# A change to a kernel

A Trainium2 kernel in raw Bass. Each change is traced through the code before it is run; then its result is given, and at the end why.

## The inputs

The reference program's inputs, by name, type and shape:

~~~text
x: float32 [4, 256, 128]
ctx_1024: float32 [4, 64, 128]
g_xattn: float32 [2]
g_ffn: float32 [2]
L0_xattn_Wq: float32 [128, 128]
L0_xattn_bq: float32 [128]
L0_xattn_Wk: float32 [128, 128]
L0_xattn_bk: float32 [128]
L0_xattn_Wv: float32 [128, 128]
L0_xattn_bv: float32 [128]
L0_ffn_router_w: float32 [8, 128]
L0_ffn_w1: float32 [8, 256, 128]
L0_ffn_w2: float32 [8, 128, 256]
L1_xattn_Wq: float32 [128, 128]
L1_xattn_bq: float32 [128]
L1_xattn_Wk: float32 [128, 128]
L1_xattn_bk: float32 [128]
L1_xattn_Wv: float32 [128, 128]
L1_xattn_bv: float32 [128]
L1_xattn_Wp: float32 [128, 128]
L1_xattn_bp: float32 [128]
L1_ffn_w_gate: float32 [384, 128]
L1_ffn_w_up: float32 [384, 128]
L1_ffn_w_down: float32 [128, 384]
~~~

## The kernel

This version passes the check below. Parts that the changes do not touch are left out, as marked.

~~~python
import numpy as np
D = 128
BATCH, SEQ, CTX = 4, 256, 64
TOKENS = BATCH * SEQ
HALVES = 2
HT = TOKENS // HALVES
TILES = HT // D
BPH = BATCH // HALVES
TPB = SEQ // D
EXPERTS = 8
FC = 2
HEADS, HD = 16, 8
INTER = 384
IC = INTER // D
# ... lines 15 to 28 left out
ROW = {"bv0": 0, "bq1": 128, "bk1": 256, "bv1": 384, "bp1": 512, "g": 640}
ROW_COLS = 644
G_XATTN0, G_XATTN1, G_FFN0, G_FFN1 = 0, 1, 2, 3
def build(nc, x, packa, packb, rows, experts, lpbq, gates, out):
# ... lines 33 to 39 left out
    X = mybir.AxisListType.X
    ctx = ExitStack()
    with ctx:
        def sb(name, shape, dt=f32):
            return ctx.enter_context(nc.sbuf_tensor(name, shape, dt))
        def sem(name):
            return ctx.enter_context(nc.semaphore(name))
        bank = [ctx.enter_context(nc.psum_tensor(f"bank{i}", [128, 512], f32)) for i in range(8)]
        stream = sb("stream", [128, 3, TOKENS])
        xin, x2, x3 = (stream[:, k, :].rearrange("p (t d) -> p t d", d=D) for k in range(3))
# ... lines 50 to 59 left out
        def B(name):
            return pb[:, PB[name]:PB[name] + D]
        def R(name, n=D):
            return row[0:1, ROW[name]:ROW[name] + n]
        ident = sb("ident", [128, 128])
        ones = sb("ones", [128, 256])
        one32 = sb("one32", [128, 32])
# ... lines 67 to 72 stand in the diff
        kT = sb("kT", [128, BATCH * CTX])
        wqk = sb("wqk", [128, BATCH * CTX])
        v0 = sb("v0", [128, HALVES, D])
# ... lines 76 to 81 left out
        NUM, DEN = D, 2 * HEADS
# ... lines 83 to 87 left out
        rstd = sb("rstd", [128, HALVES, TILES])
        shift = sb("shift", [128, HALVES, TILES])
        xn = sb("xn", [128, 8, D])
        xT = sb("xT", [128, TOKENS])
# ... lines 92 to 113 left out
        NB = 4
# ... lines 115 to 121 left out
        h_hi, h_lo = buffers(high_parts, 0, NB), buffers(low_parts, 0, NB)
        w_hi, w_lo = buffers(we_hi, 0, EXPERTS), buffers(we_lo, 0, EXPERTS)
        def raw(e):
            return wexp[:, e * 512:(e + 1) * 512]
        ge, hm = buffers(hidden, 0, NB), buffers(hidden, NB, NB)
        yT = xT
        y0 = sb("y0", [128, TOKENS])
        qe, qn, qmax, inv, qeT, ao, aoT = [], [], [], [], [], [], []
        q_exp, q_soft = sb("q_exp", [128, TOKENS]), sb("q_soft", [128, TOKENS])
        gate_rows = (q_exp, q_soft)
# ... lines 132 to 141 left out
        late_rows = [t[:, :, :].rearrange("p t d -> p (t d)") for t in (xn, x4)]
# ... lines 143 to 147 left out
        wT = sb("wT", [128, 3 * IC, D])
        wT_hi = sb("wT_hi", [128, 3 * IC, D], f32r)
        wT_lo = sb("wT_lo", [128, 3 * IC, D], f32r)
# ... lines 151 to 185 left out
        x_in = [sem(f"x_in{h}") for h in range(HALVES)]
        exp_in = [sem(f"exp_in{k}") for k in range(2)]
        pa_in, pb_in, row_in, lpbq_in, out_done = map(
            sem, ("pa_in", "pb_in", "row_in", "lpbq_in", "out_done"))
        const_ready, const_late, number_ready, pool_step = map(
            sem, ("const_ready", "const_late", "number_ready", "pool_step"))
        dve_step, zero_ready, ident_ready = map(sem, ("dve_step", "zero_ready", "ident_ready"))
        kT_mm, kT_ready, v0_mm, v0_ready, g_mm, tg_ready = map(
            sem, ("kT_mm", "kT_ready", "v0_mm", "v0_ready", "g_mm", "tg_ready"))
        wqk_mm, wqk_ready, kv1_mm, k1_ready, k1_soft = map(
            sem, ("wqk_mm", "wqk_ready", "kv1_mm", "k1_ready", "k1_soft"))
        kv_mm, kv_raw_ready, kv_ready = map(sem, ("kv_mm", "kv_raw_ready", "kv_ready"))
        var_ready, rstd_ready, xn_ready, xT_mm, xT_ready = map(
            sem, ("var_ready", "rstd_ready", "xn_ready", "xT_mm", "xT_ready"))
        s_mm, s_sub, shift_ready, xn_act, pr_ready, prT_mm, prT_ready, pv_mm = map(
            sem, ("s_mm", "s_sub", "shift_ready", "xn_act", "pr_ready", "prT_mm", "prT_ready", "pv_mm"))
        xhi_ready, xlo_ready, rw_ready, lg_mm, lg_read, dm_ready, ex_ready = map(
            sem, ("xhi_ready", "xlo_ready", "rw_ready", "lg_mm", "lg_read", "dm_ready", "ex_ready"))
# ... lines 204 to 213 stand in the diff
        yT_ready, yN_mm, x3_ready = map(sem, ("yT_ready", "yN_mm", "x3_ready"))
        q_mm, q_sub, qe_ready, qeT_mm, qeT_ready, inv_ready, qn_ready = map(
            sem, ("q_mm", "q_sub", "qe_ready", "qeT_mm", "qeT_ready", "inv_ready", "qn_ready"))
        nd_mm, ao_ready, aoT_mm, aoT_ready, proj_mm, x4_ready = map(
            sem, ("nd_mm", "ao_ready", "aoT_mm", "aoT_ready", "proj_mm", "x4_ready"))
        x4T_mm, x4T_ready, wb_scale, wb_ready, wT_mm, wT_ready, wT_split = map(
            sem, ("x4T_mm", "x4T_ready", "wb_scale", "wb_ready", "wT_mm", "wT_ready", "wT_split"))
        amax_ready = {k: sem(f"amax_ready_{k}") for k in STG}
        gmax_ready = {k: sem(f"gmax_ready_{k}") for k in STG}
        mul_ready = {k: sem(f"mul_ready_{k}") for k in STG}
        xmax_mm, xmax_ready = map(sem, ("xmax_mm", "xmax_ready"))
        nx_ready, xq_ready, gu_mm, gu_ready, n3_ready = map(
# ... lines 226 to 250 stand in the diff
            return t[:, h * HT:(h + 1) * HT]
        def tiles(t, h):
            return t[:, h * TILES:(h + 1) * TILES, :]
        def by_head(t):
            return t[:, :].rearrange("p (a c) -> p a c", c=HD)
        block = ctx.enter_context(nc.Block())
        @block.sync
        def _(sp):
            xv = x.rearrange("b (t p) d -> p (b t) d", p=128)
            sp.dma_start(xin[:, 0:TILES, :], xv[:, 0:TILES, :]).then_inc(x_in[0], 16)
            sp.dma_start(pa[:, :], packa).then_inc(pa_in, 16)
            sp.dma_start(xin[:, TILES:, :], xv[:, TILES:, :]).then_inc(x_in[1], 16)
            sp.dma_start(pb[:, :], packb).then_inc(pb_in, 16)
            for k in range(2):
# ... lines 265 to 285 stand in the diff
            sp.wait_ge(out_done, 16 * HALVES)
        @block.gpsimd
        def _(pool):
# ... lines 289 to 293 left out
            def link(ins):
                pool.wait_ge(pool_step, step(ins))
            def rstd_of(n):
                pool.wait_ge(var_ready, n)
                h = (n - 1) % HALVES
                pool.tensor_tensor(rstd[:, h, :], var[:, h, :], neg_half[:, :], ALU.pow).then_inc(rstd_ready, 1)
# ... lines 300 to 326 left out
            for e in range(4, EXPERTS):
                low_weights(e)
            for b in range(BATCH):
# ... lines 330 to 339 stand in the diff
            for k in range(BPH):
                pool.wait_ge(kv_raw_ready, k + 1)
                for h in range(HALVES):
                    b = h * BPH + k
                    pool.tensor_tensor(kv[:, b, 0:D], kv_raw[:, k, h, 0:D],
                                       head_mask[:, :, :].rearrange("p a b -> p (a b)"), ALU.mult)
# ... lines 346 to 356 stand in the diff
                    pool.wait_ge(inv_ready, h * BPH + t // TPB + 1)
                    last = pool.tensor_tensor(by_head(qn[h])[:, t * HEADS:(t + 1) * HEADS, :],
                                              by_head(qe[h])[:, t * HEADS:(t + 1) * HEADS, :],
                                              r[:, t, :].unsqueeze(2).broadcast_to([128, HEADS, HD]), ALU.mult)
# ... lines 361 to 369 left out
        def _(act):
            def evac(dst, src, ready, n, done):
                act.wait_ge(ready, n)
                act.activation(dst, src, ACT.Copy).then_inc(done, 1)
            def normalise(src, n):
# ... lines 375 to 381 stand in the diff
                last.then_inc(xn_act, 1)
            def high_weights(e):
                cols = slice(0, 512 if split(e) else 256)
                act.wait_ge(exp_in[2 * e // EXPERTS], 16)
                act.activation(w_hi[e][:, cols], raw(e)[:, cols], ACT.Copy).then_inc(we_high, 1)
            act.dma_start(row[:, :], rows).then_inc(row_in, 16)
# ... lines 388 to 391 left out
            act.activation(wqk[:, :], bank[5][:, 0:256], ACT.Copy).then_inc(wqk_ready, 1)
# ... lines 393 to 411 left out
            normalise(x2, 3)
            prob_columns(1)
            act.wait_ge(k1_soft, 1)
# ... lines 415 to 433 stand in the diff
            def gate_columns(h):
# ... lines 435 to 441 stand in the diff
                k = slice(IC * c, IC * c + IC)
                act.activation(wT_hi[:, k, :], src, ACT.Copy)
# ... lines 444 to 458 stand in the diff
            gelu(6)
            gelu(7)
            first_expert(1)
            gate_columns(1)
            gelu(8)
# ... lines 464 to 486 stand in the diff
                evac(qeT[h], bank[4 + h][:, :], qeT_mm, h + 1, qeT_ready)
            for h in range(HALVES):
                evac(aoT[h], bank[4 + h][:, :], aoT_mm, h + 1, aoT_ready)
# ... lines 490 to 495 left out
            for h in range(HALVES):
                act.wait_ge(xT_mm, 7 + h)
                act.activation(half(nx, h), bank[6 + h][:, :], ACT.Copy, scale=mul["x"][:, :]).then_inc(xq_ready, 1)
# ... lines 499 to 503 left out
            for c in range(IC):
                act.activation(ng[:, c, :], gq[:, c, :], ACT.Copy, scale=mul["g"][:, :]).then_inc(ng_ready, 1)
# ... lines 506 to 509 left out
                if c > 0:
                    act.wait_ge(sg_ready, c + 1)
                    act.activation(sq[:, c, :], sg[:, c, :], ACT.Copy, scale=SIG_STEPS).then_inc(sq_ready, 1)
# ... lines 513 to 517 left out
            for c in range(1, IC):
                act.activation(n3[:, c, :], pg[:, c, :], ACT.Copy, scale=mul["p"][:, :]).then_inc(n3_ready, 1)
            act.wait_ge(mul_ready["o"], 1)
            for n in range(1, IC * HALVES):
# ... lines 522 to 524 left out
                if h == 1:
                    act.wait_ge(n4_ready, n)
                    act.activation(half(o_hi[:, c, :], h), half(n4[:, c, :], h), ACT.Copy).then_inc(ohi_ready, 1)
        @block.vector
        def _(dve):
# ... lines 530 to 534 left out
            def link(ins):
                dve.wait_ge(dve_step, step(ins))
            dve.memset(zero16[:, :], 0.0).then_inc(zero_ready, 1)
            step(dve.memset(ident[:, :], 0.0))
            link(dve.memset(one32[:, :], 1.0))
            link(dve.tensor_tensor_scan(col32[:, :], one32[:, :], one32[:, :], 0.0, ALU.add, ALU.mult))
            link(dve.transpose(prow32[:, :], col32[:, :]))
# ... lines 542 to 547 stand in the diff
                dve.wait_ge(dve_step, m)
                for t in range(TILES):
                    m = step(dve.bn_aggr(mv[:, h, t, :], stats[:, h, t, :]))
                dve.wait_ge(dve_step, m)
                dve.tensor_scalar(var[:, h, :], mv[:, h, :, 1], LN_EPS, None, ALU.add).then_inc(var_ready, 1)
            def rstd_of(n):
# ... lines 554 to 568 left out
                dve.scalar_tensor_tensor(out=rstd[:, h, :], in0=rs_q[:, :], scalar=5.0 * RS * RS, in1=y1_,
                                         op0=ALU.add, op1=ALU.mult).then_inc(rstd_ready, 1)
            def normalise(src, n):
                h = (n - 1) % HALVES
                dve.wait_ge(rstd_ready, n)
                dve.scalar_tensor_tensor(out=shift[:, h, :], in0=mv[:, h, :, 0], scalar=-1.0,
                                         in1=rstd[:, h, :], op0=ALU.mult, op1=ALU.mult).then_inc(shift_ready, 1)
                if n > 2:
                    dve.wait_ge(xT_mm, n - 2)
                for t in range(DVE_TILES[n]):
                    last = dve.tensor_scalar(xn[:, h * TILES + t, :], src[:, h * TILES + t, :],
                                             mv[:, h, t, 0:1], rstd[:, h, t:t + 1], ALU.subtract, ALU.mult)
                last.then_inc(xn_ready, 1)
# ... lines 582 to 585 left out
            def weight_scales():
                dve.wait_ge(lpbq_in, 16)
                link(dve.tensor_reduce(wb_max[:, :], wq4[:, :, :].rearrange("p c (b k) -> p (c b) k", k=QBLOCK),
                                       X, ALU.max, apply_absolute_value=True))
                link(dve.tensor_scalar(wb_s[:, :], wb_max[:, :], 1.0 / WQMAX, QMIN_SCALE, ALU.mult, ALU.max))
                step(dve.reciprocal(wb_r[:, :], wb_s[:, :]))
            def weight_rounds():
                dve.wait_ge(dve_step, steps[0])
                dve.tensor_tensor(wb_n[:, :, :], blocks(wq4), over_block(wb_r), ALU.mult).then_inc(wb_scale, 1)
# ... lines 595 to 662 left out
            def keys_less_max():
                dve.wait_ge(k1_ready, 1)
                link(dve.tensor_reduce(k1max[:, :], keys_by_head(k1), X, ALU.max))
                dve.tensor_tensor(keys_by_head(k1), keys_by_head(k1),
                                  k1max[:, :].unsqueeze(2).broadcast_to(kwide), ALU.subtract).then_inc(k1_soft, 1)
# ... lines 668 to 670 left out
            def keys_softmax(n):
                dve.wait_ge(dve_step, n)
                link(dve.reciprocal(k1max[:, :], k1sum[:, :]))
                dve.tensor_tensor(keys_by_head(k1), keys_by_head(k1e),
                                  k1max[:, :].unsqueeze(2).broadcast_to(kwide), ALU.mult).then_inc(k1_soft, 1)
# ... lines 676 to 699 left out
            top_values(0)
            normalise(x2, 4)
            gates_of(0, top_places(0))
# ... lines 703 to 726 stand in the diff
                if k == 0:
                    dve.wait_ge(y0_ready, h + 1)
                    dve.tensor_tensor(half(y0, h), half(y0, h), half(late_rows[0], h), ALU.mult).then_inc(late_gated, 1)
                else:
                    dve.wait_ge(y_done, GATED)
                    dve.tensor_tensor(half(y1, h), bank[h][:, :], half(late_rows[1], h), ALU.mult)\
                        .then_inc(late_gated, 1)
            def late_sum(h):
# ... lines 735 to 763 stand in the diff
                                         scalar=tg[:, G_FFN0:G_FFN0 + 1],
                                         in1=tiles(x2, h).rearrange("p t d -> p (t d)"),
# ... lines 766 to 775 stand in the diff
            def sums_inverted(h):
                for k in range(BPH):
                    dve.wait_ge(nd_mm, h * BPH + k + 1)
                    dve.reciprocal(inv[h][:, k * TPB:(k + 1) * TPB, :, :].rearrange("p t k a -> p t (k a)"),
                                   nd(h, k)[:, :, NUM:]).then_inc(inv_ready, 1)
            def attention(h):
                for t in range(TILES):
                    k = t // TPB
                    dve.wait_ge(inv_ready, h * BPH + k + 1)
# ... lines 785 to 789 left out
            def add_q(h, n):
                dve.wait_ge(dve_step, n)
                dve.wait_ge(qn_ready, h + 1)
                dve.tensor_tensor(ao[h], ao[h], qn[h][:, :], ALU.add).then_inc(ao_ready, 1)
            def add_linear_attention(h):
                dve.wait_ge(proj_mm, h + 1)
                dve.scalar_tensor_tensor(out=tiles(x4, h).rearrange("p t d -> p (t d)"), in0=bank[2 + h][:, :],
                                         scalar=tg[:, G_XATTN1:G_XATTN1 + 1],
                                         in1=tiles(x3, h).rearrange("p t d -> p (t d)"),
# ... lines 799 to 810 stand in the diff
            sums_inverted(1)
            add_q(1, attention(1))
            add_linear_attention(0)
            statistics(x4, 0)
            add_linear_attention(1)
            normalise(x4, 7)
            def tokens_max(column, t):
# ... lines 818 to 828 stand in the diff
            def max_over(k, n):
                dve.wait_ge(dve_step, steps[0])
                dve.tensor_reduce(amax1[k][:, :], amax[k][:, 0:n], X, ALU.max).then_inc(amax_ready[k], 1)
# ... lines 832 to 856 left out
            dve.tensor_reduce(xmax[:, :], bank[3][0:1, 0:128], X, ALU.max).then_inc(xmax_ready, 1)
# ... lines 858 to 947 left out
            for h in range(HALVES):
                dve.wait_ge(dn_mm, h + 1)
                dve.scalar_tensor_tensor(out=half(res, h), in0=bank[6 + h][:, :], scalar=tscale[:, :],
                                         in1=half(x4T, h), op0=ALU.mult, op1=ALU.add).then_inc(res_ready, 1)
        @block.tensor
        def _(pe):
            mm = pe.matmul
# ... lines 955 to 961 stand in the diff
                return last
            def normalised(dst, n):
# ... lines 964 to 970 stand in the diff
                    last = transposes(dst, xn, h, range(DVE_TILES[n], TILES))
                last.then_inc(xT_mm, 1)
            def three(dst, whi, wlo, xh, xl, start, stop, low_ready=None):
                mm(dst, whi, xh, start=start, stop=False)
                mm(dst, wlo, xh, start=False, stop=False)
                if low_ready:
                    pe.wait_ge(*low_ready)
                return mm(dst, whi, xl, start=False, stop=stop)
            def bias_rows(dst, k):
                for part in (row_hi, row_lo):
                    mm(dst[:, :], ones_r[:, :], part[:, k, :].unsqueeze(1).broadcast_to([1, TILES, D]),
                       start=(part is row_hi), stop=False)
# ... lines 983 to 992 left out
            def score_products(h):
                s = bank[h][:, 0:TILES * CTX]
                pe.wait_ge(xT_ready, h + 1)
# ... lines 996 to 1001 left out
            def prob_columns(h):
                pe.wait_ge(pr_ready, h + 1)
                for k in range(TPB):
                    at = (1 - h) * 256 + k * D
# ... lines 1006 to 1020 left out
            mm(bank[0][:, 0:256], A("wkT", D), A("ctxT", 256), start=True, stop=True).then_inc(kT_mm, 1)
            keep_warm(7, 5)
            pe.wait_ge(kT_ready, 1)
            mm(bank[5][:, 0:256], A("wq", D), kT[:, :], start=True, stop=True).then_inc(wqk_mm, 1)
            keep_warm(7, 6)
            pe.wait_ge(ident_ready, 4)
# ... lines 1027 to 1029 left out
            mm(bank[2][:, 0:4], ones[0:1, 0:128], R("g", 4), start=True, stop=True).then_inc(g_mm, 1)
# ... lines 1031 to 1044 left out
            context_rows(bank[2][:, 0:256], B("wkT"), R("bk1")).then_inc(kv1_mm, 1)
            context_rows(bank[2][:, 256:512], B("wvT"), R("bv1")).then_inc(kv1_mm, 1)
            keep_warm(6, 6)
            prob_columns(1)
# ... lines 1049 to 1057 stand in the diff
                    if n == 0:
                        pe.wait_ge(xhi_ready, h + 1)
                        pe.wait_ge(we_split, e + 1)
                        if p >= NB:
                            pe.wait_ge(gelu_done, p - NB + 1)
                        mm(out_, w_hi[e][:, k], half(xhi, h), start=True, stop=False)
                    elif n == 1:
                        mm(out_, w_lo[e][:, k], half(xhi, h), start=False, stop=False)
# ... lines 1066 to 1073 stand in the diff
                    k = slice(h * HT + t * D, h * HT + (t + 1) * D)
                    at = t * EXPERTS
                    last = three(bank[2 + h][:, at:at + EXPERTS], xhi[:, k], xlo[:, k], rw_hi[:, :], rw_lo[:, :],
                                 True, True)
                    if t < TILES - 1:
# ... lines 1079 to 1116 stand in the diff
            def experts_to_tokens(h):
                pe.wait_ge(yT_ready, h + 1)
                for t in range(TILES):
                    last = pe.transpose(bank[4 + h][:, t * D:(t + 1) * D], half(yT, h)[:, t * D:(t + 1) * D],
                                        ident[:, :])
                last.then_inc(yN_mm, 1)
            def gate_columns(h):
                pe.wait_ge(lg_read, h + 1)
                pe.wait_ge(gate_ready, h + 1)
                for t in range(TILES):
                    last = pe.transpose(bank[2 + h][0:EXPERTS, t * D:(t + 1) * D], gate_[:, h * TILES + t, :],
                                        ident[:, :])
                last.then_inc(gateT_mm, 1)
            pe.wait_ge(exp_in[0], 16)
            first_pair(0)
# ... lines 1132 to 1148 stand in the diff
            y_first(6)
# ... lines 1150 to 1163 stand in the diff
                    rows_ = slice(k * CTX, (k + 1) * CTX)
                    for h in range(HALVES):
                        last = mm(bank[2 + k][:, h * (D + 1):(h + 1) * (D + 1)], k1[rows_, h, :], v1[rows_, h, :],
                                  start=True, stop=True)
# ... lines 1168 to 1197 stand in the diff
                    at = (t % TPB) * (NUM + DEN)
                    last = mm(nd_bank(h, t // TPB)[:, at:at + NUM + DEN], qeT[h][:, t * D:(t + 1) * D],
                              kv[:, h * BPH + t // TPB, :], start=True, stop=True)
# ... lines 1201 to 1222 left out
            pe.transpose(bank[3][0:1, 0:128], amax1["x"][:, 0:1], ident[:, :]).then_inc(xmax_mm, 1)
# ... lines 1224 to 1228 left out
            pe.wait_ge(wT_split, IC)
# ... lines 1230 to 1251 left out
def kernel(**inputs):
# ... lines 1253 to 1262 left out
    rows = np.concatenate([a["L0_xattn_bv"], a["L1_xattn_bq"], a["L1_xattn_bk"], a["L1_xattn_bv"],
# ... lines 1264 to 1276 left out
    gates = nc.dram_tensor("gates", (EXPERTS, TOKENS), _mybir.dt.float32).ap()
# ... lines 1278 to 1280 left out
~~~

## The check

Each version is built for the chip and then run in the instruction-level simulator with its race detector on. The run must end, and the outputs must be finite and agree with the reference within bounds. A version can fail by a data race, a semaphore race, a deadlock, NaN or inf, wrong values, a read of memory that it has not written, or a refusal by the build. The simulator fills memory that was never written with NaN and refuses most reads of bytes that still belong to an earlier tile. The race detector takes semaphore waits and drains, with what follows from them, as order. Queue order serves between TensorE's matmuls and transposes, except in the row-tile case below; on another engine it does not order a compute instruction's write after an earlier compute instruction's read, whatever the distance. It also counts as data races, when nothing orders them, two engines on one PSUM bank and 32-partition quadrant, reads included; two matmuls from different row tiles of one tiling mode into one bank and quadrant; and two Pool instructions in which different Q7 cores both read or both write the same 16 partitions, the cores being counted from each operand's start partition. A wait on an engine's compute instruction covers its earlier compute instructions. Most reads of SBUF or PSUM bytes last written under another tensor's name are refused, padding included.

## Change 1, to the kernel above

~~~diff
--- before.py
+++ after.py
@@ -67,6 +67,9 @@
         col32 = sb("col32", [128, 32])
         prow32 = sb("prow32", [128, 32])
         zero16 = sb("zero16", [128, 512], f16)
+        centre = sb("centre", [128, 128])
+        wqc = sb("wqc", [128, D])
+        bq_rows = sb("bq_rows", [128, D])
         head_mask = sb("head_mask", [128, HEADS, HD])
         number = sb("number", [128, EXPERTS])
         neg_half = sb("neg_half", [128, TILES])
@@ -204,10 +207,9 @@
         gate_ready, gateT_mm = map(sem, ("gate_ready", "gateT_mm"))
         gateT_ready = [sem(f"gateT_ready{h}") for h in range(HALVES)]
         gates_out = [sem(f"gates_out{h}") for h in range(HALVES)]
-        third_in = [sem(f"third_in{h}") for h in range(HALVES)]
         late_in = [sem(f"late_in{e}") for e in range(2)]
         pv_read, y0_ready, late_gated = map(sem, ("pv_read", "y0_ready", "late_gated"))
-        rows_in = [sem(f"rows_in{odd}") for odd in range(2)]
+        rows_in = [sem(f"rows_in{k}") for k in range(4)]
         we_high, we_split, z_ready = map(sem, ("we_high", "we_split", "z_ready"))
         gelu_done, gated, hi_done, lo_done, y_done = map(
             sem, ("gelu_done", "gated", "hi_done", "lo_done", "y_done"))
@@ -226,25 +228,36 @@
             sem, ("nx_ready", "xq_ready", "gu_mm", "gu_ready", "n3_ready"))
         ng_ready, sg_ready, sq_ready, nu_ready, n4_ready, ohi_ready, olo_ready = map(
             sem, ("ng_ready", "sg_ready", "sq_ready", "nu_ready", "n4_ready", "ohi_ready", "olo_ready"))
+        centre_ready, wqc_mm, wqc_ready, q_read = map(sem, ("centre_ready", "wqc_mm", "wqc_ready", "q_read"))
+        bias_in = sem("bias_in")
         dn_mm, res_ready, nx_high, ohi_dve, scale_ready = map(
             sem, ("dn_mm", "res_ready", "nx_high", "ohi_dve", "scale_ready"))
         UNITS = EXPERTS * HALVES * FC
         FIRST = HALVES * FC
         LATE = 2
         GATED = LATE * FIRST
-        NATIVE = (0, 1, EXPERTS - 1)
-        ORDER = [0, 1, 4, 5, 2, 3] + list(range(6, UNITS))
+        NATIVE = (0, 1, 2, EXPERTS - 1)
+        LAST = UNITS - 2 * FIRST
+        ORDER = [0, 1, 4, 5, 2, 3] + list(range(6, LAST))
+        ORDER += [LAST + e * FIRST + h * FC + c for h in range(HALVES) for e in range(2) for c in range(FC)]
+        UNIT = [(u // FIRST, (u // FC) % HALVES, u % FC) for u in ORDER]
+        RING = 4
         def split(e):
             return e not in NATIVE
-        def place_of(u):
-            return ORDER.index(u)
-        def split_count(u):
-            return sum(split(k // FIRST) for k in range(u + 1))
-        def slot_user(u):
-            return max((k for k in range(u % NB, u, NB) if split(k // FIRST)), default=None)
-        DVE_TILES = {1: 2, 2: 4, 3: 2, 4: 2, 5: 2, 6: 2, 7: 2, 8: 2}
+        def split_count(p):
+            return sum(split(UNIT[k][0]) for k in range(p + 1))
+        def slot_user(p):
+            return max((k for k in range(p % NB, p, NB) if split(UNIT[k][0])), default=None)
+        def pair_of(p):
+            return (p - GATED) // FC
+        PAIRS = [UNIT[p][:2] for p in range(GATED, UNITS, FC)]
+        def rows_at(k):
+            return half(gate_rows[k % RING // HALVES], k % HALVES)
+        DVE_TILES = {1: 2, 2: 4, 3: 2, 4: 2, 7: 2, 8: 2}
         def by_act(n):
-            return sum(DVE_TILES[k] < TILES for k in range(1, n + 1))
+            return sum(DVE_TILES[k] < TILES for k in DVE_TILES if k <= n)
+        def norms_to(n):
+            return sum(k <= n for k in DVE_TILES)
         def nd_bank(h, k):
             return bank[6 + h] if k == 0 else bank[h]
         def half(t, h):
@@ -265,21 +278,24 @@
                 part = slice(k * EXPERTS * 256, (k + 1) * EXPERTS * 256)
                 sp.dma_start(wexp[:, part], experts[:, part]).then_inc(exp_in[k], 16)
             sp.dma_start(wq4[:, :, :], lpbq).then_inc(lpbq_in, 16)
+            at = ROW["bq1"]
+            sp.dma_start(bq_rows[:, :], rows[0:1, at:at + D].broadcast_to([128, D])).then_inc(bias_in, 16)
             for h in range(HALVES):
                 sp.wait_ge(gateT_ready[h], 1)
                 sp.dma_start(half(gates, h), half(gateT, h)).then_inc(gates_out[h], 16)
                 sp.wait_ge(gates_out[h], 16)
-                sp.dma_start(half(gate_rows[0], h), half(gates, h)[2:3, :].broadcast_to([128, HT]))\
-                    .then_inc(third_in[h], 16)
-            for e in range(3, EXPERTS):
-                if e >= 4:
-                    sp.wait_ge(gated, (e - 3) * HALVES * FC)
-                sp.dma_start(gate_rows[e % 2][:, :], gates[e:e + 1, :].broadcast_to([128, TOKENS]))\
-                    .then_inc(rows_in[e % 2], 16)
-                if e == 3:
-                    for k in range(LATE):
-                        sp.dma_start(late_rows[k], gates[k:k + 1, :].broadcast_to([128, TOKENS]))\
-                            .then_inc(late_in[k], 16)
+                e = PAIRS[h][0]
+                sp.dma_start(rows_at(h), half(gates, h)[e:e + 1, :].broadcast_to([128, HT])).then_inc(rows_in[h], 16)
+            for k in range(HALVES, len(PAIRS)):
+                e, h = PAIRS[k]
+                if k >= RING:
+                    sp.wait_ge(gated, (k - RING + 1) * FC)
+                sp.dma_start(rows_at(k), half(gates, h)[e:e + 1, :].broadcast_to([128, HT]))\
+                    .then_inc(rows_in[k % RING], 16)
+                if k == RING - 1:
+                    for late in range(LATE):
+                        sp.dma_start(late_rows[late], gates[late:late + 1, :].broadcast_to([128, TOKENS]))\
+                            .then_inc(late_in[late], 16)
             for h in range(HALVES):
                 sp.wait_ge(res_ready, h + 1)
                 sp.dma_start(half(out, h), half(res, h)).then_inc(out_done, 16)
@@ -330,10 +346,17 @@
                 pool.tensor_tensor(kv[:, b, D + HEADS:], head_mask[:, :, 0], head_mask[:, :, 0], ALU.mult)
             pool.wait_ge(row_in, 16)
             pool.tensor_tensor(ones_r[:, :], ones[0:1, 0:128], ones[0:1, 0:128], ALU.mult)
-            for k, name in enumerate(("bq1", "bp1")):
+            for k, name in ((1, "bp1"),):
                 link(pool.tensor_tensor(row_hi[:, k, :], R(name), ones[0:1, 0:128], ALU.mult))
                 pool.tensor_tensor(row_lo[:, k, :], R(name), row_hi[:, k, :].bitcast(f32), ALU.subtract)
             pool.drain().then_inc(const_late, 1)
+            def low_columns(c):
+                pool.wait_ge(wT_ready, c + 1)
+                k = slice(IC * c, IC * c + IC)
+                pool.tensor_tensor(wT_lo[:, k, :], wT[:, k, :], wT_hi[:, k, :].bitcast(f32), ALU.subtract)\
+                    .then_inc(wT_split, 1)
+            for c in range(IC):
+                low_columns(c)
             rstd_of(5)
             rstd_of(6)
             mask = head_mask[:, :, 0]
@@ -346,11 +369,6 @@
                     pool.tensor_tensor(kv[:, b, D:D + HEADS], kv_raw[:, k, h, D:D + 1].broadcast_to([128, HEADS]), mask,
                                        ALU.mult)
             pool.drain().then_inc(kv_ready, 1)
-            for c in range(IC):
-                pool.wait_ge(wT_ready, c + 1)
-                k = slice(IC * c, IC * c + IC)
-                pool.tensor_tensor(wT_lo[:, k, :], wT[:, k, :], wT_hi[:, k, :].bitcast(f32), ALU.subtract)\
-                    .then_inc(wT_split, 1)
             for h in range(HALVES):
                 r = inv[h][:, :, 1, :]
                 for t in range(TILES):
@@ -375,7 +393,7 @@
                 h = (n - 1) % HALVES
                 if n > 2:
                     act.wait_ge(xT_mm, n - 2)
-                act.wait_ge(shift_ready, n)
+                act.wait_ge(shift_ready, norms_to(n))
                 for t in range(DVE_TILES[n], TILES):
                     last = act.activation(xn[:, h * TILES + t, :], src[:, h * TILES + t, :], ACT.Identity,
                                           bias=shift[:, h, t:t + 1], scale=rstd[:, h, t:t + 1])
@@ -415,19 +433,18 @@
             act.activation(k1e[:, :, :], k1[:, :, :], ACT.Exp).then_inc(k1_soft, 1)
             evac(half(xhi, 0), bank[0][:, :], xT_mm, 3, xhi_ready)
             act.activation(table_load[:, 0:1], row[0:1, 0:1], ACT.Gelu)
-            def gelu(u):
-                p = place_of(u)
+            def gelu(p):
                 act.wait_ge(z_ready, p + 1)
                 if NB <= p < GATED + NB:
                     act.wait_ge(y_done, p - NB + 1)
                 elif p >= GATED + NB:
                     act.wait_ge(gated, p - NB - GATED + 1)
                 act.activation(ge[p % NB][:, :], bank[4 + p % NB][:, :], ACT.Gelu).then_inc(gelu_done, 1)
-            def high(u):
-                act.wait_ge(gated, u - GATED + 1)
-                if slot_user(u) is not None:
-                    act.wait_ge(y_done, slot_user(u) + 1)
-                act.activation(h_hi[u % NB][:, :], hm[u % NB][:, :], ACT.Copy).then_inc(hi_done, 1)
+            def high(p):
+                act.wait_ge(gated, p - GATED + 1)
+                if slot_user(p) is not None:
+                    act.wait_ge(y_done, slot_user(p) + 1)
+                act.activation(h_hi[p % NB][:, :], hm[p % NB][:, :], ACT.Copy).then_inc(hi_done, 1)
             def gate_tanh(h):
                 act.wait_ge(dm_ready, h + 1)
                 act.activation(ex_[:, h, :], g2_[:, h, :], ACT.Tanh, scale=0.5).then_inc(ex_ready, 1)
@@ -435,7 +452,7 @@
                 act.wait_ge(gateT_mm, h + 1)
                 act.activation(half(gateT, h), bank[2 + h][0:EXPERTS, :], ACT.Copy).then_inc(gateT_ready[h], 1)
             def first_expert(h):
-                evac(half(y0, h), bank[h][:, :], y_done, place_of(FC * h + FC - 1) + 1, y0_ready)
+                evac(half(y0, h), bank[h][:, :], y_done, ORDER.index(FC * h + FC - 1) + 1, y0_ready)
             def weight_columns(c):
                 act.wait_ge(wT_mm, c + 1)
                 src = bank[c % 2][:, 0:IC * D].rearrange("p (c d) -> p c d", d=D)
@@ -444,15 +461,15 @@
                 act.activation(wT[:, k, :], src, ACT.Copy).then_inc(wT_ready, 1)
             gelu(0)
             gelu(1)
-            gelu(4)
-            gelu(5)
+            gelu(2)
+            gelu(3)
             gate_tanh(0)
             normalise(x2, 4)
             first_expert(0)
             evac(half(xhi, 1), bank[1][:, :], xT_mm, 4, xhi_ready)
             high_weights(3)
-            gelu(2)
-            gelu(3)
+            gelu(4)
+            gelu(5)
             gate_columns(0)
             high_weights(4)
             gate_tanh(1)
@@ -464,23 +481,24 @@
             gelu(9)
             high_weights(5)
             gelu(10)
+            gelu(11)
             high_weights(6)
-            gelu(11)
             high_weights(7)
-            for u in range(GATED, UNITS):
-                if split(u // FIRST):
-                    high(u)
-                if 2 * FIRST <= u - 2 and u + 2 < UNITS:
-                    gelu(u + 2)
-                if u in (26, 29, 30):
-                    weight_columns({26: 0, 29: 1, 30: 2}[u])
+            for p in range(GATED, UNITS):
+                if split(UNIT[p][0]):
+                    high(p)
+                if GATED + NB <= p + 2 < UNITS:
+                    gelu(p + 2)
+                if p in (26, 28, 30):
+                    weight_columns((p - 26) // 2)
+                if p == 23:
+                    evac(wqc[:, :], bank[1][:, 0:D], wqc_mm, 1, wqc_ready)
             act.activation(table_load[:, 1:2], row[0:1, 0:1], ACT.Exp)
+            for h in range(HALVES):
+                evac(half(xT, h), bank[6 + h][:, :], xT_mm, 5 + h, xT_ready)
             for k in range(BPH):
                 evac(kv_raw[:, k, :, :].rearrange("p h d -> p (h d)"), bank[2 + k][:, 0:HALVES * (D + 1)],
                      kv_mm, k + 1, kv_raw_ready)
-            for h in range(HALVES):
-                normalise(x3, 5 + h)
-                evac(half(xT, h), bank[6 + h][:, :], xT_mm, 5 + h, xT_ready)
             for h in range(HALVES):
                 act.wait_ge(q_sub, h + 1)
                 act.activation(qe[h][:, :], qe[h][:, :], ACT.Exp).then_inc(qe_ready, 1)
@@ -542,6 +560,8 @@
             for q in range(0, 128, 32):
                 dve.tensor_tensor(ident[q:q + 32, q:q + 32], col32[q:q + 32, :], prow32[q:q + 32, :], ALU.is_equal)\
                     .then_inc(ident_ready, 1)
+            dve.wait_ge(ident_ready, 4)
+            dve.tensor_scalar(centre[:, :], ident[:, :], -1.0 / D, None, ALU.add).then_inc(centre_ready, 1)
             def statistics(src, h):
                 for t in range(TILES):
                     m = step(dve.bn_stats(stats[:, h, t, :], src[:, h * TILES + t, :]))
@@ -703,24 +723,26 @@
             low_tokens(1)
             keys_sum()
             keys_softmax(steps[0])
+            weight_scales()
+            weight_rounds()
             top_values(1)
             gates_of(1, top_places(1))
-            def gate_unit(u):
-                e, h = u // FIRST, (u // FC) % HALVES
-                dve.wait_ge(gelu_done, u + 1)
-                if e == 2:
-                    dve.wait_ge(third_in[h], 16)
-                elif u % FIRST == 0:
-                    dve.wait_ge(rows_in[e % 2], 16 * ((e - 1) // 2))
-                if u >= GATED + NB:
-                    dve.wait_ge(hi_done, split_count(u - NB))
-                dve.tensor_tensor(hm[u % NB][:, :], ge[u % NB][:, :], half(gate_rows[e % 2], h), ALU.mult)\
-                    .then_inc(gated, 1)
-            def low(u):
-                dve.wait_ge(hi_done, split_count(u))
-                if slot_user(u) is not None:
-                    dve.wait_ge(y_done, slot_user(u) + 1)
-                dve.tensor_tensor(h_lo[u % NB][:, :], hm[u % NB][:, :], h_hi[u % NB][:, :].bitcast(f32),
+            def gate_unit(p):
+                k = pair_of(p)
+                dve.wait_ge(gelu_done, p + 1)
+                if UNIT[p][2] == 0:
+                    dve.wait_ge(rows_in[k % RING], 16 * (k // RING + 1))
+                if p >= GATED + NB:
+                    if split(UNIT[p - NB][0]):
+                        dve.wait_ge(hi_done, split_count(p - NB))
+                    else:
+                        dve.wait_ge(y_done, p - NB + 1)
+                dve.tensor_tensor(hm[p % NB][:, :], ge[p % NB][:, :], rows_at(k), ALU.mult).then_inc(gated, 1)
+            def low(p):
+                dve.wait_ge(hi_done, split_count(p))
+                if slot_user(p) is not None:
+                    dve.wait_ge(y_done, slot_user(p) + 1)
+                dve.tensor_tensor(h_lo[p % NB][:, :], hm[p % NB][:, :], h_hi[p % NB][:, :].bitcast(f32),
                                   ALU.subtract).then_inc(lo_done, 1)
             def late_gate(k, h):
                 dve.wait_ge(late_in[k], 16)
@@ -735,29 +757,24 @@
                 dve.wait_ge(late_gated, LATE * HALVES)
                 dve.tensor_tensor(half(y0, h), half(y0, h), half(y1, h), ALU.add).then_inc(late_gated, 1)
             gate_unit(GATED)
-            for u in range(GATED, UNITS):
-                if u + 1 < UNITS:
-                    gate_unit(u + 1)
-                if split(u // FIRST):
-                    low(u)
-                if u == 10:
-                    weight_scales()
-                elif u == 13:
-                    weight_rounds()
-                elif u == 16:
+            for p in range(GATED, UNITS):
+                if p + 1 < UNITS:
+                    gate_unit(p + 1)
+                if split(UNIT[p][0]):
+                    low(p)
+                if p == 16:
                     weight_values()
-                elif u in (18, 19):
-                    late_gate(1, u - 18)
-                elif u in (21, 22):
-                    late_gate(0, u - 21)
-                elif u in (25, 27):
-                    late_sum((u - 25) // 2)
+                elif p in (18, 19):
+                    late_gate(1, p - 18)
+                elif p in (21, 22):
+                    late_gate(0, p - 21)
+                elif p in (24, 25):
+                    late_sum(p - 24)
             def experts_sum(h):
-                dve.wait_ge(y_done, UNITS - 2 * (HALVES - 1 - h))
+                dve.wait_ge(y_done, UNITS - 2 * FC * (HALVES - 1 - h))
                 dve.wait_ge(late_gated, LATE * HALVES + h + 1)
                 dve.tensor_tensor(half(yT, h), bank[2 + h][:, :], half(y0, h), ALU.add).then_inc(yT_ready, 1)
             experts_sum(0)
-            experts_sum(1)
             def add_experts(h):
                 dve.wait_ge(yN_mm, h + 1)
                 dve.scalar_tensor_tensor(out=tiles(x3, h).rearrange("p t d -> p (t d)"), in0=bank[4 + h][:, :],
@@ -766,10 +783,19 @@
                                          op0=ALU.mult, op1=ALU.add).then_inc(x3_ready, 1)
                 dve.wait_ge(x3_ready, h + 1)
             wide = [128, TILES * HEADS, HD]
+            def q_values(h):
+                dve.wait_ge(bias_in, 16)
+                dve.wait_ge(rstd_ready, 5 + h)
+                dve.wait_ge(q_mm, h + 1)
+                for t in range(TILES):
+                    k = slice(t * D, (t + 1) * D)
+                    n = dve.scalar_tensor_tensor(out=qe[h][:, k], in0=bank[h][:, k], scalar=rstd[:, h, t:t + 1],
+                                                 in1=bq_rows[:, :], op0=ALU.mult, op1=ALU.add)
+                n.then_inc(q_read, 1)
             def q_less_max(h):
-                dve.wait_ge(q_mm, h + 1)
-                link(dve.tensor_reduce(qmax[h][:, :], by_head(bank[h]), X, ALU.max))
-                dve.tensor_tensor(by_head(qe[h]), by_head(bank[h]), qmax[h][:, :].unsqueeze(2).broadcast_to(wide),
+                dve.wait_ge(q_read, h + 1)
+                link(dve.tensor_reduce(qmax[h][:, :], by_head(qe[h]), X, ALU.max))
+                dve.tensor_tensor(by_head(qe[h]), by_head(qe[h]), qmax[h][:, :].unsqueeze(2).broadcast_to(wide),
                                   ALU.subtract).then_inc(q_sub, 1)
             def nd(h, k):
                 return nd_bank(h, k)[:, 0:TPB * (NUM + DEN)].rearrange("p (t c) -> p t c", c=NUM + DEN)
@@ -799,12 +825,12 @@
                                          op0=ALU.mult, op1=ALU.add).then_inc(x4_ready, 1)
                 dve.wait_ge(x4_ready, h + 1)
             add_experts(0)
+            experts_sum(1)
             statistics(x3, 0)
             add_experts(1)
-            normalise(x3, 5)
             statistics(x3, 1)
-            normalise(x3, 6)
-            for h in range(HALVES):
+            for h in range(HALVES):
+                q_values(h)
                 q_less_max(h)
             sums_inverted(0)
             add_q(0, attention(0))
@@ -818,11 +844,11 @@
                 step(dve.tensor_reduce(amax["x"][:, column:column + 1], t.rearrange("p t d -> p (t d)"),
                                        X, ALU.max, apply_absolute_value=True))
             statistics(x4, 1)
-            dve.wait_ge(xn_ready, 7)
+            dve.wait_ge(xn_ready, norms_to(7))
             dve.wait_ge(xn_act, by_act(7))
             tokens_max(0, tiles(xn, 0))
             normalise(x4, 8)
-            dve.wait_ge(xn_ready, 8)
+            dve.wait_ge(xn_ready, norms_to(8))
             tokens_max(1, tiles(xn, 1)[:, 0:TILES // 2, :])
             dve.wait_ge(xn_act, by_act(8))
             tokens_max(2, tiles(xn, 1)[:, TILES // 2:, :])
@@ -955,7 +981,7 @@
             def keep_warm(b, n):
                 for _ in range(n):
                     mm(bank[b][:, 0:256], zero16[:, 0:128], zero16[:, 0:256], start=True, stop=True)
-            WARM_XN = {5: (7, 0), 6: (7, 0), 7: (1, 4), 8: (1, 20)}
+            WARM_XN = {7: (1, 4), 8: (1, 20)}
             def transposes(dst, src, h, which=range(TILES)):
                 for t in which:
                     last = pe.transpose(dst[:, t * 128:(t + 1) * 128], src[:, h * TILES + t, :], ident[:, :])
@@ -964,7 +990,7 @@
                 if n in WARM_XN:
                     keep_warm(*WARM_XN[n])
                 h = (n - 1) % HALVES
-                pe.wait_ge(xn_ready, n)
+                pe.wait_ge(xn_ready, norms_to(n))
                 last = transposes(dst, xn, h, range(DVE_TILES[n]))
                 if DVE_TILES[n] < TILES:
                     pe.wait_ge(xn_act, by_act(n))
@@ -1049,9 +1075,8 @@
             normalised(bank[0], 3)
             attend(1)
             keep_warm(1, 4)
-            def z_passes(u, which):
-                e, h, c = u // FIRST, (u // FC) % HALVES, u % FC
-                p = place_of(u)
+            def z_passes(p, which):
+                e, h, c = UNIT[p]
                 out_ = bank[4 + p % NB][:, :]
                 k = slice(c * D, (c + 1) * D)
                 for n in which:
@@ -1066,8 +1091,8 @@
                     else:
                         pe.wait_ge(xlo_ready, h + 1)
                         mm(out_, w_hi[e][:, k], half(xlo, h), start=False, stop=True).then_inc(z_ready, 1)
-            def z_unit(u):
-                z_passes(u, (0, 1, 2))
+            def z_unit(p):
+                z_passes(p, (0, 1, 2))
             def logits(h, beside):
                 pe.wait_ge(xlo_ready, h + 1)
                 for t in range(TILES):
@@ -1079,38 +1104,39 @@
                         z_passes(beside[t // 2], (0, 1) if t % 2 == 0 else (2,))
                 last.then_inc(lg_mm, 1)
                 z_passes(beside[1], (2,))
-            def first_pair(h):
-                for u in (FC * h, FC * h + 1):
-                    z_passes(u, (0, 1))
-                for u in (FC * h, FC * h + 1):
-                    z_passes(u, (2,))
-            def y_first(u):
-                e, h, c = u // FIRST, (u // FC) % HALVES, u % FC
+            def first_pair(p):
+                for k in (p, p + 1):
+                    z_passes(k, (0, 1))
+                for k in (p, p + 1):
+                    z_passes(k, (2,))
+            def y_first(p):
+                e, h, c = UNIT[p]
                 k = slice(256 + c * D, 256 + (c + 1) * D)
-                p = place_of(u)
                 pe.wait_ge(gelu_done, p + 1)
                 if e > 0 and c == 0:
                     pe.wait_ge(y0_ready, h + 1)
                 mm(bank[h][:, :], raw(e)[:, k], ge[p % NB][:, :], start=c == 0, stop=c == FC - 1).then_inc(y_done, 1)
-            def y_unit(u):
-                e, h, c = u // FIRST, (u // FC) % HALVES, u % FC
+            def y_unit(p):
+                e, h, c = UNIT[p]
                 k = slice(256 + c * D, 256 + (c + 1) * D)
                 start, stop = e == LATE and c == 0, e == EXPERTS - 1 and c == FC - 1
                 if start:
                     pe.wait_ge(gateT_ready[h], 1)
                 if split(e):
-                    pe.wait_ge(hi_done, split_count(u))
-                    last = three(bank[2 + h][:, :], w_hi[e][:, k], w_lo[e][:, k], h_hi[u % NB][:, :],
-                                 h_lo[u % NB][:, :], start, stop, (lo_done, split_count(u)))
+                    pe.wait_ge(hi_done, split_count(p))
+                    last = three(bank[2 + h][:, :], w_hi[e][:, k], w_lo[e][:, k], h_hi[p % NB][:, :],
+                                 h_lo[p % NB][:, :], start, stop, (lo_done, split_count(p)))
                 else:
-                    pe.wait_ge(gated, u - GATED + 1)
-                    last = mm(bank[2 + h][:, :], raw(e)[:, k], hm[u % NB][:, :], start=start, stop=stop)
+                    pe.wait_ge(gated, p - GATED + 1)
+                    last = mm(bank[2 + h][:, :], raw(e)[:, k], hm[p % NB][:, :], start=start, stop=stop)
                 last.then_inc(y_done, 1)
             def weight_columns(c):
                 pe.wait_ge(wb_ready, 1)
                 pe.wait_ge(late_gated, HALVES)
                 if c >= 2:
                     pe.wait_ge(wT_ready, c - 1)
+                if c == 1:
+                    pe.wait_ge(wqc_ready, 1)
                 for k in range(IC):
                     last = pe.transpose(bank[c % 2][:, k * D:(k + 1) * D], wb_i[:, IC * c + k, :], ident[:, :])
                 last.then_inc(wT_mm, 1)
@@ -1132,17 +1158,17 @@
             pe.wait_ge(rw_ready, 1)
             pe.wait_ge(k1_ready, 2)
             pe.wait_ge(pv_read, HALVES)
-            logits(0, (4, 5))
+            logits(0, (2, 3))
             y_first(0)
             y_first(1)
             normalised(bank[1], 4)
+            y_first(2)
+            y_first(3)
+            gate_columns(0)
+            first_pair(4)
+            logits(1, (6, 7))
             y_first(4)
             y_first(5)
-            gate_columns(0)
-            first_pair(1)
-            logits(1, (6, 7))
-            y_first(2)
-            y_first(3)
             z_unit(8)
             gate_columns(1)
             z_unit(9)
@@ -1150,14 +1176,18 @@
             y_first(7)
             z_unit(10)
             z_unit(11)
-            for u in range(GATED, UNITS):
-                if u == UNITS - 1:
+            for p in range(GATED, UNITS):
+                if p == UNITS - 3:
                     experts_to_tokens(0)
-                y_unit(u)
-                if u + NB < UNITS:
-                    z_unit(u + NB)
-                if u in (25, 28, 29):
-                    weight_columns({25: 0, 28: 1, 29: 2}[u])
+                y_unit(p)
+                if p + NB < UNITS:
+                    z_unit(p + NB)
+                if p == 22:
+                    pe.wait_ge(centre_ready, 1)
+                    pe.wait_ge(late_gated, HALVES)
+                    mm(bank[1][:, 0:D], centre[:, :], B("wqT"), start=True, stop=True).then_inc(wqc_mm, 1)
+                if p in (25, 27, 29):
+                    weight_columns((p - 25) // 2)
             def key_products():
                 pe.wait_ge(k1_soft, 3)
                 for k in range(BPH):
@@ -1168,30 +1198,28 @@
                     last.then_inc(kv_mm, 1)
             pe.wait_ge(const_late, 1)
             pe.wait_ge(wT_ready, IC)
-            for h in range(HALVES):
-                bias_rows(bank[h], 0)
             experts_to_tokens(1)
+            pe.wait_ge(x3_ready, 1)
+            transposes(bank[6], x3, 0).then_inc(xT_mm, 1)
             key_products()
-            keep_warm(6, 8)
-            for h in range(HALVES):
-                normalised(bank[6 + h], 5 + h)
+            pe.wait_ge(x3_ready, HALVES)
+            transposes(bank[7], x3, 1).then_inc(xT_mm, 1)
+            for h in range(HALVES):
                 pe.wait_ge(xT_ready, 3 + h)
                 for t in range(TILES):
-                    last = mm(bank[h][:, t * D:(t + 1) * D], half(xT, h)[:, t * D:(t + 1) * D], B("wqT"),
-                              start=False, stop=(t == TILES - 1))
+                    last = mm(bank[h][:, t * D:(t + 1) * D], half(xT, h)[:, t * D:(t + 1) * D], wqc[:, :],
+                              start=True, stop=True)
                 last.then_inc(q_mm, 1)
-            pe.wait_ge(x3_ready, HALVES)
+            pe.wait_ge(kv_raw_ready, BPH)
+            for k in range(HALVES):
+                bias_rows(bank[2 + k], 1)
+            keep_warm(5, 4)
             for h in range(HALVES):
                 pe.wait_ge(qe_ready, h + 1)
                 for t in range(TILES):
                     last = pe.transpose(bank[4 + h][:, t * D:(t + 1) * D], qe[h][:, t * D:(t + 1) * D], ident[:, :])
                 last.then_inc(qeT_mm, 1)
-                if h == 0:
-                    keep_warm(7, 3)
-                else:
-                    pe.wait_ge(kv_raw_ready, BPH)
-                    for k in range(HALVES):
-                        bias_rows(bank[2 + k], 1)
+                keep_warm(5 if h == 0 else 6, 3)
                 pe.wait_ge(kv_ready, 1)
                 pe.wait_ge(qeT_ready, h + 1)
                 for t in range(TILES):
~~~

### Trace

1. Hunks in order.
- New SBUF tensors `centre`, `wqc`, `bq_rows`.
- `third_in` removed; `rows_in` becomes four semaphores. New `centre_ready`, `wqc_mm`, `wqc_ready`, `q_read`, `bias_in`.
- Expert 2 becomes native; `ORDER`, `UNIT`, `PAIRS`, `rows_at` index by place; norms 5 and 6 leave `DVE_TILES`.
- SP: `bq_rows` load, half-row gate loads in a ring of four.
- Pool: bias row 0 gone, `low_columns` earlier.
- Act: place indices, `wqc` evacuation, `xT` straight from x3 transposes.
- DVE: `centre`, earlier weight scales, `q_values`, shifted late sums.
- PE: `wqc` product on bank 1, x3 transposes to banks 6 and 7, q products on banks 0 and 1, `keep_warm` on banks 5 and 6.

2. Order tables. UNITS = 32, GATED = 8, LAST = 24. Places 0 to 7 are units 0,1,4,5,2,3,6,7. Places 24 to 31 are units 24,25,28,29,26,27,30,31, which means (6,0),(7,0),(6,1),(7,1) in pairs. Bank 2 gets `start` at place 8 and `stop` at place 27; bank 3 runs from place 10 to place 31. `y_done` rises in place order: the `y_first` calls go 0 to 7, then `y_unit` 8 to 31. `first_expert(0)` waits for 2, `first_expert(1)` for ORDER.index(3)+1 = 6. Both match.

3. Gate-row ring. Pair 4 rewrites slot 0 after `gated` >= 2, and pair 0 used places 8 and 9. Pair 11 waits for `gated` >= 16, places 8 to 23, which covers pair 7 at places 22 and 23. DVE wants `rows_in[k % RING]` at 16, 32, 48. The reload cannot be issued until DVE passed the previous count, so two loads never share a semaphore in flight. `gates_out` for both halves is waited before pair 2, so the DRAM reads are ordered.

4. The `hm` and `h_hi` slots. Can place 12 overwrite slot 0 under a PE read? Place 8 is native, so `dve.wait_ge(y_done, p - NB + 1)` asks for 9, which is `y_unit(8)`. Place 28 waits for `hi_done` of place 24; its low pass is also ordered, because `gelu_done` 29 follows `z_unit(28)`, and PE issued that after `y_unit(24)` with its `lo_done` wait. Place 30 waits for `y_done` 27, from native place 26. `slot_user(28)` is 24, `slot_user(29)` is 25. All hold.

5. Does the loop tail deadlock? PE at place 29 first waits for `yT_ready` 1. DVE reaches `experts_sum(0)` after `gate_unit(31)`, which needs `y_done` 28 and `gelu_done` 32. `z_unit(31)` was issued at PE place 27, and Act's gelu(31) follows high(29). `low(29)` needs only `hi_done` and `y_done` 26. The sum itself needs `y_done` 32 - 4 = 28 and `late_gated` 5, reached at DVE place 24. Nothing here needs `y_unit(29)`.

6. `weight_columns`. PE issues at 25, 27, 29 and Act drains at 26, 28, 30. Column 1 uses bank 1 after `wqc_ready`; Act evacuates wqc at place 23, PE made it at 22 after `late_gated` 2, which DVE gives at 18 and 19. Column 2 reuses bank 0 after `wT_ready` 1. The chain advances.

7. Norm counts. `norms_to(7)` = 5 and `norms_to(8)` = 6; the producers `shift_ready` and `xn_ready` fire for n = 1,2,3,4,7,8. `by_act(7)` = 4, from n = 1,3,4,7. `rstd_ready` still counts to 6 through Pool's `rstd_of(5)` and `rstd_of(6)`. `xT_mm` gets 5 and 6 from the two x3 transposes, so the later 7 and 8 stand.

8. The q arithmetic. `centre` is I - 1/D, symmetric, so wqc is the centred weight. x3 times wqc, times rstd, plus bq equals the old normalised product. `q_values` has one PSUM tensor input, one SBUF tensor and a pointer scalar, legal for VectorE. The four products in one bank each use `start=True` on distinct columns; the Trainium skill's PSUM page says `first_mm` clears bits and not data, and nothing accumulates there. `bias_in` orders the `bq_rows` read. `q_less_max` waits for `q_read` before reading `qe`, and `link` orders its in-place write.

9. Banks 6 and 7 for x3. The gelu reads of these banks are all covered by `gelu_done` 32 behind `yT_ready`. Act evacuates to `xT` after `xT_mm` 5 and 6, when PE has finished reading `yT`. The PE waits `xT_ready` 3 and 4 free both banks.

10. `keep_warm(5, 4)`. Bank 5 held expert tokens for half 1, read by `add_experts(1)`. `pe.wait_ge(x3_ready, HALVES)` stands earlier on PE, so this write is ordered.

11. `keep_warm(5 if h == 0 else 6, 3)`. Which data are in these banks on each trip?
- Trip h = 0: the transposes fill bank 4, warm-up writes bank 5, already free. Then the attention products go to `nd_bank(0, t // TPB)`: t = 0,1 to bank[6 + 0] = bank 6, t = 2,3 to bank 0. Each tile is 128 + 32 = 160 columns, so bank 6 holds columns 0 to 319.
- Trip h = 1: after `qe_ready` 2, transposes fill bank 5, and the warm-up now writes zeros to `bank[6][:, 0:256]` with `start=True`. After that come banks 7 and 1.

So the warm-up lands on the numerators and sums just produced for half 0, k = 0.

12. Is the DVE read of bank 6 done by then? `sums_inverted(0)` waits for `nd_mm` 1 and reads `nd(0, 0)[:, :, NUM:]`, columns 128 to 159 and 288 to 319; `attention(0)` is built on the same products. On PE, between the h = 0 products and the warm-up, the printed waits are only `qe_ready` 2. Act produces qe[1] after `q_sub` 2, which DVE issues before `sums_inverted(0)`. It therefore proves nothing about that read. The wait for `kv_ready` comes after the warm-up and is already met. Lines 1201 onward are left out, so a wait at the end of the trip cannot be seen; the printed lines give none.

13. The old loop had `keep_warm(7, 3)` at h = 0 only, when bank 7 was still empty, and no warm-up at h = 1. Bank 6 at h = 1 is a new access. The Trainium skill's PSUM page says a TensorE write and a VectorE read of one bank and quadrant at once collide, and that the chip does not arbitrate. If PE runs ahead, the denominators at columns 128 to 159 also become zero before their reciprocal, giving inf. The absence of order is what stands on every schedule.

14. Remaining places. `key_products` on banks 2 and 3 follows `yT_ready` 2. `bias_rows` on them follows `kv_raw_ready` 2. `row_hi[:, 0]` is unwritten now, and its printed reader is gone. Pool's `low_columns` waits only on Act's `wT_ready`, so no cycle forms.

15. Weighing. The loops, counts and ring hold. The one fault found is the PE warm-up on bank 6 at h = 1, unordered against VectorE's reads of half 0's results. Zeroed sums and inf could follow, but the detector should meet the unordered pair first. The forecast is a data race on PSUM bank 6.

Verdict before the run: it fails with a data race (chance of passing: 7 in 100).

### Result

The version failed with a data race.

~~~text
PsumBankConflict: PSUM bank conflict (core 0): DVE READ(bank6) and the earlier PE WRITE(bank6) both use PSUM bank 6, partitions 0-31, and nothing orders them: the earlier instruction is PE instruction #354 and engine DVE is only synchronized with PE instructions through #345.
Prior Instruction I-1743 :  PE Matmult out=[dt.float32@bank6_set:[[512, 128], [1, 256]]] in=[dt.float16@zero16_set:[[512, 128], [1, 256]], dt.float16@zero16_set:[[512, 128], [1, 128]]] start_tensor_calc=True stop_tensor_calc=True tile_size=(128, 128) tile_position=(0, 0) 
Current Instruction I-928 : DVE Reciprocal wait:S[nd_mm]>=1 out=[dt.float32@inv0_set:[[128, 128], [1, 64]]] in=[dt.float32@bank6_set+128:[[512, 128], [160, 2], [1, 32]]]  update:S[inv_ready]++1
~~~

## Trying a fix

Steps 11 to 13 found this. PE #354, a zero16 matmul on bank6, is the h = 1 keep_warm; DVE Reciprocal I-928 reads bank6+128 after nd_mm>=1, so DVE knows PE only through #345. Bank 7 is already free, through xT_ready 4.

~~~diff
--- before.py
+++ after.py
@@ -1220,5 +1220,5 @@
                     last = pe.transpose(bank[4 + h][:, t * D:(t + 1) * D], qe[h][:, t * D:(t + 1) * D], ident[:, :])
                 last.then_inc(qeT_mm, 1)
-                keep_warm(5 if h == 0 else 6, 3)
+                keep_warm(5 if h == 0 else 7, 3)
                 pe.wait_ge(kv_ready, 1)
                 pe.wait_ge(qeT_ready, h + 1)
~~~

The h = 1 warm-up moves to bank 7, last read by Act's xT evacuation, which PE awaited through xT_ready 4. The products of half 1, k = 0 overwrite it later in the trip with start=True, and DVE reads them only after nd_mm 3. No count changes. The remaining risk is a second fault behind the first, likely in the left-out aliases of inv or qmax; the printed chains around qe, rstd and banks 0 to 5 look ordered. Chance of passing: 88 in 100.

The patched version passed the check.

With the h = 1 warm-up on bank 7, the check finds no race and the outputs agree within bounds; it was not run on a chip. The patch cures the fault: it moves the write off the shared bank, adds no wait, and gives up neither an overlap nor a part of the change. The forecast's doubt about the aliases of `inv` and `qmax` rested on left-out lines, and no second fault appeared. The printed lines show no other place to mend.

## Why change 1 failed

The deciding rule is that two engines may not use one PSUM bank and quadrant without order between them; the check states it, and the Trainium skill's PSUM page gives the hardware reason. Before the change the loop had a warm-up at h = 0 only, on bank 7, so no warm-up stood between half 0's products and their readers.

A chip would be exposed too (not run): the PSUM page describes collisions with wrong reads, and an early warm-up zeroes numerators and the denominators in columns 128 to 159.

The trace in hindsight. Steps 11 and 12 decided it and hold. Recounted: 128 + 32 = 160 columns per tile, `norms_to(7)` = 5, `by_act(7)` = 4, `y_done` 28 for `experts_sum(0)`. Step 12 left open a wait in the omitted lines at the end of the trip; the message settles that none orders this pair. The run of the patched version, which keeps the gate-row ring, the place order and the `wqc` path, supports steps 3 to 10 within the check. Step 15 named no second fault, and the run showed none. One phrase of step 13 is wrong: at the old `keep_warm(7, 3)` bank 7 was not empty. It held the transposes of `normalised(bank[6 + h], 5 + h)` for h = 1, which Act had already evacuated, as PE's wait for `xT_ready` 4 shows; the bank was free, so the conclusion stands.

To carry over. When a warm-up matmul is added to a loop or given another PSUM bank, list for each trip what that bank holds and which PE wait follows its last reader; a wait on an event that the reading engine issues before that read does not show that the read is done.
